# A change to a kernel

A Trainium2 kernel in raw Bass. Each change is traced through the code before it is run; then its result is given, and at the end why.

## The inputs

The reference program's inputs, by name, type and shape:

~~~text
L0_attn_x: float32 [2, 2048, 256]
L0_attn_w_attn: float32 [768, 256]
L0_attn_b_attn: float32 [768]
L0_attn_w_proj: float32 [256, 256]
L0_attn_b_proj: float32 [256]
L0_ffn_w_red: float32 [256, 16]
L0_ffn_wg: float32 [8, 16]
L0_ffn_w1: float32 [8, 256, 1024]
L0_ffn_b1: float32 [8, 1024]
L0_ffn_w2: float32 [8, 1024, 256]
L0_ffn_b2: float32 [8, 256]
L1_attn_mask: bool [4, 512]
L1_attn_W_qk: float32 [256, 1024]
L1_attn_W_v: float32 [256, 256]
L1_attn_W_out: float32 [256, 256]
L1_attn_b_out: float32 [256]
L1_attn_conv: float32 [8, 21]
L1_ffn_U1: float32 [256, 64]
L1_ffn_V1: float32 [64, 1024]
L1_ffn_b1: float32 [1024]
L1_ffn_U2: float32 [1024, 64]
L1_ffn_V2: float32 [64, 256]
L1_ffn_b2: float32 [256]
~~~

## The kernel

This version passes the check below. Parts that the changes do not touch are left out, as marked.

~~~python
from contextlib import ExitStack
import concourse.bass as bass
from concourse import mybir
F32 = mybir.dt.float32
BF16 = mybir.dt.bfloat16
I32 = mybir.dt.int32
ALU = mybir.AluOpType
ACT = mybir.ActivationFunctionType
AX = mybir.AxisListType
P = 128
CHUNK = 512
EPS = 1e-5
BIG = 1e30
def hold(engine, c):
    engine.sem_inc(c.passed, 1)
# ... lines 16 to 29 left out
def layernorm_transpose(nc, c, layer, X, XT):
    with ExitStack() as ctx:
        sb = lambda n, s, d=F32: ctx.enter_context(nc.sbuf_tensor(f"{layer}_{n}", s, d))
        sem = lambda n: c.sem(f"{layer}_{n}")
# ... lines 34 to 41 left out
        xt_ps = ctx.enter_context(nc.psum_tensor(f"{layer}_ln_xt_ps", [P, 2, 2, CHUNK], F32))
# ... lines 43 to 120 left out
def project_qkv0(nc, c, XT, w_attn, b_attn, QS0, KS0, V0):
    NH, HD = 16, 16
    C = NH * HD
    SCALE = HD ** -0.5
    with ExitStack() as ctx:
        sb = lambda n, s, d=F32: ctx.enter_context(nc.sbuf_tensor(n, s, d))
        sem = c.sem
# ... lines 128 to 138 left out
        proj_ps = ctx.enter_context(nc.psum_tensor("p0_proj", [P, 4, CHUNK], F32))
        v_ps = ctx.enter_context(nc.psum_tensor("p0_v_ps", [P, 4, CHUNK], F32))
# ... lines 141 to 243 left out
def experts_and_penalties(nc, c, XT, X, w_red, wg, w1, b1, w2, b2, QS0, KS0, FFQ, FFK):
    NB, T, NH, HD = 2, 2048, 16, 16
    ROWS = 6 * HD
    BUDGET = int(T * 0.2) - 1
    tri = lambda k: k * (k + 1) // 2
    ff_chunks = lambda b, q4, t: b * 40 + 4 * tri(q4) + t * (q4 + 1)
    blocks = lambda b, q4: b * 4 + q4
    NE, F, GD, D = 8, 1024, 16, 256
    NT = 32
    NF = F // P
    with ExitStack() as ctx:
        sb = lambda n, s, d=F32: ctx.enter_context(nc.sbuf_tensor(n, s, d))
        sem = c.sem
        ps = lambda n, s: ctx.enter_context(nc.psum_tensor(n, s, F32))
# ... lines 258 to 277 left out
        S = sb("s_S", [P, T])
        carry = sb("s_carry", [P, T])
        FF = sb("s_FF", [P, 4, T])
        FFT = sb("s_FFT", [P, T // P, CHUNK])
# ... lines 282 to 298 left out
        order_set, exp_done, y_scaled, y_added = sem("order_set"), sem("exp_done"), sem("y_scaled"), sem("y_added")
# ... lines 300 to 393 left out
        with nc.Block() as block:
            @block.sync
            def _(sp):
                with sp.Fori(0, NB) as b:
                    for q4 in range(4):
                        e, u, W = blocks(b, q4), q4 % 2, CHUNK * (q4 + 1)
# ... lines 400 to 412 left out
            def _(pool):
                pool.sem_inc(y_added, 2)
                pool.sem_inc(ff_free, 1)
                with pool.Fori(0, NB) as b:
                    for q4 in range(4):
# ... lines 418 to 449 left out
                        for t in range(4):
                            n_keys = (4 * q4 + t + 1) * P
# ... lines 452 to 463 left out
            def _(act):
                act.sem_inc(y_done, 1)
                with act.Fori(0, NB) as b:
                    for q4 in range(4):
# ... lines 468 to 484 left out
                        for J in range(4 * (q4 + 1)):
                            c0 = max(0, J - 4 * q4) * P
# ... lines 487 to 489 left out
            def _(pe):
# ... lines 491 to 494 left out
                with pe.Fori(0, NB) as b:
                    for q4 in range(4):
                        nch, nj = q4 + 1, 4 * (q4 + 1)
# ... lines 498 to 540 left out
                        pe.wait_ge(ff_final, (blocks(b, q4) + 1) * 4)
                        for J in range(nj):
                            if J >= 4:
                                pe.wait_ge(fft_done, b * 40 + 4 * tri(q4) + J - 3)
                            for t in range(max(0, J - 4 * q4), 4):
                                last = pe.transpose(y_ps[:, J % 4, t * P:(t + 1) * P], FF[:, t, J * P:(J + 1) * P], c.ident[:])
                            last.then_inc(fft_ready, 1)
                        pe.wait_ge(fft_done, b * 40 + 4 * tri(q4) + nj)
            @block.vector
            def _(dve):
                with dve.Fori(0, NB) as b:
                    for q4 in range(4):
                        nch = q4 + 1
                        bi = blocks(b, q4)
                        dve.wait_ge(ff_free, bi + 1)
                        for t in range(4):
                            for ch in range(nch):
                                n = ff_chunks(b, q4, t) + ch
                                k = t * nch + ch
# ... lines 560 to 562 left out
                                if have:
                                    dve.wait_ge(ff_done, n)
                                    old = slice(ch * CHUNK, ch * CHUNK + have)
                                    dve.tensor_tensor(FF[:, t, old], y_ps[:, 2 * (k % 2), 0:have], carry[:, old], ALU.add)
                                    m = dve.tensor_tensor(carry[:, old], y_ps[:, 2 * (k % 2) + 1, 0:have], carry[:, old], ALU.add)
                                if have < w:
                                    new = slice(ch * CHUNK + have, ch * CHUNK + w)
                                    dve.tensor_copy(FF[:, t, new], y_ps[:, 2 * (k % 2), have:w])
# ... lines 571 to 576 left out
                        dve.wait_ge(ff_masked, (bi + 1) * 4)
                        hold(dve, c)
                        with dve.Fori(0, NBIT) as i:
# ... lines 580 to 584 left out
                            for t in range(t0, 4):
                                n_keys = (4 * q4 + t + 1) * P
                                if t >= t0 + 2:
                                    dve.wait_ge(chain, v + t - t0)
                                dve.tensor_scalar((less, equal)[t % 2][:, 0:n_keys], FF[:, t, 0:n_keys], cand[:].bitcast(F32)[:, t:t + 1], 0.0,
                                                  ALU.is_lt, ALU.add, accum_out=below[:, t:t + 1]).then_inc(chain, 1)
# ... lines 591 to 594 left out
                            hold(dve, c)
# ... lines 596 to 598 left out
                        for t in range(t0, 4):
                            n_keys = (4 * q4 + t + 1) * P
                            th = thr[:].bitcast(F32)[:, t:t + 1]
                            v = s1 + (t - t0) * 7
                            dve.tensor_scalar(equal[:, 0:n_keys], FF[:, t, 0:n_keys], th, None, ALU.is_equal)
                            dve.tensor_scalar(less[:, 0:n_keys], FF[:, t, 0:n_keys], th, 0.0, ALU.is_lt, ALU.add,
                                              accum_out=below[:, t:t + 1]).then_inc(chain, 1)
                            dve.wait_ge(chain, v + 1)
                            dve.tensor_scalar(need[:, t:t + 1], below[:, t:t + 1], -1.0, float(BUDGET), ALU.mult, ALU.add).then_inc(chain, 1)
                            dve.tensor_tensor_scan(S[:, 0:n_keys], c.ones[:, 0:1].broadcast_to([P, n_keys]), equal[:, 0:n_keys], 0.0,
                                                   ALU.mult, ALU.add).then_inc(chain, 1)
                            dve.wait_ge(chain, v + 3)
                            dve.scalar_tensor_tensor(equal[:, 0:n_keys], S[:, 0:n_keys], need[:, t:t + 1], equal[:, 0:n_keys],
                                                     ALU.is_le, ALU.mult).then_inc(chain, 1)
                            dve.wait_ge(chain, v + 4)
                            dve.tensor_tensor(less[:, 0:n_keys], less[:, 0:n_keys], equal[:, 0:n_keys], ALU.add).then_inc(chain, 1)
                            dve.wait_ge(chain, v + 5)
                            dve.tensor_scalar(less[:, 0:n_keys], less[:, 0:n_keys], 0.5, BIG, ALU.is_lt, ALU.mult).then_inc(chain, 1)
                            dve.wait_ge(chain, v + 6)
                            dve.tensor_tensor(FF[:, t, 0:n_keys], FF[:, t, 0:n_keys], less[:, 0:n_keys], ALU.add).then_inc(chain, 1)
                            dve.wait_ge(chain, v + 7)
                        dve.sem_inc(kept, 1)
        with nc.Block() as block:
            @block.tensor
            def _(pe):
                for t in range(NT):
                    pe.transpose(h_ps[0:NE, t % 2, 0:P], gates[:, t, :], c.ident[:]).then_inc(gT_ready, 1)
                    pe.wait_ge(gT_done, t + 1)
                    if t >= 4:
                        pe.wait_ge(bias_done, t - 3)
                    pe.matmul(y_ps[:, t % 4, 0:D], gT[:, t % 2, :], b2_sb[:], start=True, stop=True).then_inc(bias_ready, 1)
            @block.scalar
            def _(act):
                for t in range(NT):
                    act.wait_ge(gT_ready, t + 1)
                    if t >= 2:
                        act.wait_ge(bias_ready, t - 1)
                    act.activation(gT[:, t % 2, :], h_ps[0:NE, t % 2, 0:P], ACT.Copy).then_inc(gT_done, 1)
            @block.vector
            def _(dve):
                for t in range(NT):
                    dve.wait_ge(bias_ready, t + 1)
                    dve.tensor_tensor(X[:, t, :], y_ps[:, t % 4, 0:D], X[:, t, :], ALU.add).then_inc(bias_done, 1)
def selective_attention(nc, c, QS0, KS0, V0, FFQ, FFK, Y0):
    NB, T, NH, HD = 2, 2048, 16, 16
# ... lines 644 to 669 stand in the diff
        max_ps = ps("a0_max_ps", [P, 2, CHUNK])
        t_ps = ps("a0_t_ps", [P, 4, CHUNK])
        pv_ps = ps("a0_pv_ps", [P, CHUNK])
# ... lines 673 to 847 stand in the diff
        sb = lambda n, s, d=F32: ctx.enter_context(nc.sbuf_tensor(f"{layer}_{n}", s, d))
        sem = lambda n: c.sem(f"{layer}_{n}")
        ps = lambda n, s: ctx.enter_context(nc.psum_tensor(f"{layer}_{n}", s, F32))
        w_in = sb("o_w_in", [P, 2, D])
        W = sb("o_W", [P, 2, D])
        bias_row = sb("o_bias", [P, D])
        y = sb("o_y", [P, 2, 4, D])
        yT = sb("o_yT", [P, 2, 2, CHUNK])
        t_ps = ps("o_t_ps", [P, 2, 2, CHUNK])
        o_ps = ps("o_o_ps", [P, 4, CHUNK])
        w_loaded, w_turned, w_ready, biased = sem("w_loaded"), sem("w_turned"), sem("w_ready"), sem("biased")
        y_loaded = [sem(f"y_loaded{u}") for u in range(2)]
        yT_ready, yT_done, o_ready, o_done = sem("yT_ready"), sem("yT_done"), sem("o_ready"), sem("o_done")
        Yf = Y.rearrange("b t f -> (b t) f")
        block = ctx.enter_context(nc.Block())
        @block.sync
        def _(sp):
            sp.dma_start(w_in[:], w.rearrange("(h p) n -> p h n", p=P)).then_inc(w_loaded, 16)
            sp.dma_start(bias_row[:], bias.rearrange("(a n) -> a n", a=1).broadcast_to([P, D])).then_inc(w_loaded, 16)
            with sp.Fori(0, 4) as it:
                for u in range(2):
                    ch = it * 2 + u
                    sp.wait_ge(yT_ready, ch + 1)
                    sp.dma_start(y[:, u], Yf[bass.ds(ch * CHUNK, CHUNK), :].rearrange("(t p) f -> p t f", p=P)).then_inc(y_loaded[u], 16)
        @block.gpsimd
        def _(pool):
            pool.wait_ge(w_loaded, 32)
            pool.tensor_tensor(X[:], X[:], bias_row[:].rearrange("p (a n) -> p a n", a=1).broadcast_to([P, 32, D]), ALU.add).then_inc(biased, 1)
        @block.scalar
        def _(act):
            act.sem_inc(yT_done, 1)
            act.wait_ge(w_turned, 1)
            if w_is_transposed:
                act.activation(W[:], o_ps[:, 0:2, 0:D], ACT.Copy).then_inc(w_ready, 1)
            else:
                act.activation(W[:], w_in[:], ACT.Copy).then_inc(w_ready, 1)
            with act.Fori(0, 4) as it:
                for u in range(2):
# ... lines 886 to 888 left out
                    act.activation(yT[:, u], t_ps[:, u], ACT.Copy).then_inc(yT_done, 1)
        @block.tensor
        def _(pe):
# ... lines 892 to 894 left out
            for out_half in range(2):
                for in_half in range(2):
                    m = pe.transpose(o_ps[:, in_half, out_half * P:(out_half + 1) * P],
                                     w_in[:, out_half, in_half * P:(in_half + 1) * P], c.ident[:])
            m.then_inc(w_turned, 1)
            pe.wait_ge(w_ready, 1)
            with pe.Fori(0, 4) as it:
                for u in range(2):
# ... lines 903 to 905 left out
                    for half in range(2):
                        for t in range(4):
                            m = pe.transpose(t_ps[:, u, half, t * P:(t + 1) * P], y[:, u, t, half * P:(half + 1) * P], c.ident[:])
# ... lines 909 to 911 left out
                    for t in range(4):
                        for half in range(2):
                            m = pe.matmul(o_ps[:, t, 0:D], yT[:, u, half, t * P:(t + 1) * P], W[:, half, :], start=(half == 0), stop=(half == 1))
                    m.then_inc(o_ready, 1)
        @block.vector
        def _(dve):
            dve.sem_inc(o_done, 1)
            dve.wait_ge(biased, 1)
            with dve.Fori(0, 8) as ch:
                dve.wait_ge(o_ready, ch + 1 + 1)
                dve.tensor_tensor(X[:, bass.ds(ch * 4, 4), :], o_ps[:, :, 0:D], X[:, bass.ds(ch * 4, 4), :], ALU.add).then_inc(o_done, 1)
def project_qkv1(nc, c, XT, W_qk, W_v, QA1, KA1, V1):
    NH, DQ, DV, D = 8, 64, 32, 256
    SCALE = DQ ** -0.5
    with ExitStack() as ctx:
        sb = lambda n, s, d=F32: ctx.enter_context(nc.sbuf_tensor(n, s, d))
        sem = c.sem
        ps = lambda n, s: ctx.enter_context(nc.psum_tensor(n, s, F32))
        wqk = sb("p1_wqk", [P, 2, 2 * NH * DQ])
# ... lines 931 to 943 left out
        def _(pool):
            pool.dma_start(wqk[:], W_qk.rearrange("(h p) n -> p h n", p=P)).then_inc(w_loaded, 16)
            pool.dma_start(wv[:], W_v.rearrange("(h p) n -> p h n", p=P)).then_inc(w_loaded, 16)
            with pool.Fori(0, 4) as it:
                for u in range(2):
                    ch = it * 2 + u
                    pool.wait_ge(v_ready, ch + 1)
                    pool.dma_start(xt[:, u, :, :], XT[bass.ds(ch, 1), :, :, :].rearrange("a p h t -> (a p) h t")).then_inc(xt_loaded[u], 16)
        @block.sync
        def _(sp):
            with sp.Fori(0, 4) as it:
                for u in range(2):
                    ch = it * 2 + u
                    b, t0 = ch // 4, (ch % 4) * CHUNK
                    for m in range(8):
                        sp.wait_ge(full_ready, ch * 8 + m + 1 + 1)
                        dst = QA1 if m < 4 else KA1
                        sp.dma_start(dst[bass.ds(b * NH + 2 * (m % 4), 2), 0:DQ, bass.ds(t0, CHUNK)], full[:, m, :]).then_inc(full_stored[m], 16)
# ... lines 962 to 990 left out
        def _(pe):
            pe.wait_ge(w_loaded, 32)
            pe.sem_inc(v_ready, 2)
            with pe.Fori(0, 4) as it:
                for u in range(2):
                    ch = it * 2 + u
                    pe.wait_ge(xt_loaded[u], it * 16 + 16)
                    for m in range(8):
# ... lines 999 to 1002 left out
                        for half in range(2):
                            last = pe.matmul(proj_ps[:, m % 4, :], wqk[:, half, m * P:(m + 1) * P], xt[:, u, half, :],
# ... lines 1005 to 1007 left out
                    for t in range(4):
                        for half in range(2):
                            last = pe.matmul(v_ps[:, t, 0:D], xt[:, u, half, t * P:(t + 1) * P], wv[:, half, :],
                                             start=(half == 0), stop=(half == 1))
                    last.then_inc(v_ready, 1)
BAND = 9
BW = P + 2 * BAND
def bias_operands(nc, c, conv, QA1, KA1, EXT, BQ, BK):
    NH, NT, T, NREL = 8, 16, 2048, 21
    L = BW + P - 1
    FAR = (L - NREL) // 2
    with ExitStack() as ctx:
        sb = lambda n, s, d=F32: ctx.enter_context(nc.sbuf_tensor(n, s, d))
        sem = c.sem
# ... lines 1022 to 1025 left out
        before = sb("b_before", [NT, T])
        after = sb("b_after", [NT, T])
# ... lines 1028 to 1066 left out
        def _(dve):
# ... lines 1068 to 1083 left out
            first, last = slice(0, BAND), slice(P + BAND, BW)
# ... lines 1085 to 1087 left out
def relative_attention(nc, c, QA1, KA1, V1, BQ, BK, Y1):
    NB, T, NH, DQ, DV = 2, 2048, 8, 64, 32
    NT = T // P
    SR, ONE, KR = DQ + NT, 96, 97
    GH = 4
    NG = NH // GH
    NS = NG * 4
    NCH = T // CHUNK
    MC = 16 * NCH
    B2, R2 = 96, 112
    with ExitStack() as ctx:
        sb = lambda n, s, d=F32: ctx.enter_context(nc.sbuf_tensor(n, s, d))
        sem = c.sem
        ps = lambda n, s: ctx.enter_context(nc.psum_tensor(n, s, F32))
        kg = sb("a1_kg", [P, NG, GH, T])
        qg = sb("a1_qg", [P, 2, GH, CHUNK])
        ks = sb("a1_ks", [P, 2, GH, T], BF16)
        qs = sb("a1_qs", [P, 2, GH, CHUNK], BF16)
        vg = sb("a1_vg", [P, NG, NT, GH, DV])
        bq = sb("a1_bq", [P, GH, BW])
        bk = sb("a1_bk", [P, NG, GH, BW])
        part_max = sb("a1_part_max", [P, GH * 4, NCH])
        neg_max = sb("a1_neg_max", [P, GH * 4])
        nmT = sb("a1_nmT", [GH * 4, P])
        probs = sb("a1_probs", [P, 2, GH, CHUNK])
        total = sb("a1_total", [P, GH, CHUNK])
        oT = sb("a1_oT", [P, 2, CHUNK])
        recip = sb("a1_recip", [P, 4, GH])
        y = sb("a1_y", [P, 4, GH, DV])
        max_ps = ps("a1_max_ps", [P, 2, CHUNK])
        t_ps = ps("a1_t_ps", [P, 4, CHUNK])
        pv_ps = ps("a1_pv_ps", [P, 2, CHUNK])
        fixed_set, bq_loaded, max_ready, max_done, nm_ready, nm_turned, nm_copied, rows_loaded = (
            sem("fixed_set"), sem("bq_loaded"), sem("max_ready"), sem("max_done"), sem("nm_ready"), sem("nm_turned"),
            sem("nm_copied"), sem("rows_loaded"))
# ... lines 1123 to 1126 left out
        t_ready, exp_done, added, pv_done, o_copied, o_turned, y_steps, y_stored = (
            sem("t_ready"), sem("exp_done"), sem("added"), sem("pv_done"), sem("o_copied"), sem("o_turned"), sem("y_steps"), sem("y_stored"))
# ... lines 1129 to 1142 left out
        def _(sp):
            sp.sem_inc(y_stored, 16)
            sp.wait_ge(fixed_set, 5)
            with sp.Fori(0, NB) as b:
# ... lines 1147 to 1158 left out
                def store_y(s):
                    sp.wait_ge(y_steps, (b * NS + s) * 2 + 2 + 1)
                    sp.dma_start(Y1[bass.ds(b, 1), (s % 4) * CHUNK:(s % 4 + 1) * CHUNK, (s // 4) * GH * DV:(s // 4 + 1) * GH * DV].rearrange("a (t p) f -> (a p) t f", p=P),
                                 y[:].rearrange("p t h e -> p t (h e)")).then_inc(y_stored, 16)
# ... lines 1163 to 1212 left out
                def maxima_rows(s):
                    act.wait_ge(nm_turned, b * NS + s + 1)
                    act.activation(nmT[:], max_ps[0:GH * 4, 0, 0:P], ACT.Copy).then_inc(nm_copied, 1)
                    act.wait_ge(nm_copied, b * NS + s + 1)
                    act.dma_start(qg[ONE:KR, s % 2].rearrange("o h (t p) -> o (h t) p", p=P), nmT[:]).then_inc(rows_loaded, 16)
# ... lines 1218 to 1247 left out
                def max_chunk(s, k):
                    gi, g, q4 = b * NS + s, s // 4, s % 4
                    h, t, ch = k // (4 * NCH), k // NCH % 4, k % NCH
                    if k == 0:
                        pe.wait_ge(q_high, (gi + 1) * 4)
                        pe.wait_ge(q_mid, gi + 1)
                        pe.wait_ge(bq_loaded, (b * NG + g + 1) * 16)
                        pe.wait_ge(y_steps, b * NS * 2 + 2 * max(0, s - 1) + 1)
                    if k % MC % (4 * NCH) == 0 and q4 == 0:
                        pe.wait_ge(k_high, (b * NG + g) * 3 * GH + 3 * h + 3)
                        pe.wait_ge(k_mid, (b * NG + g) * 2 * GH + 2 * h + 2)
                    if k >= 2:
                        pe.wait_ge(max_done, gi * MC + k - 1)
                    i0 = (4 * q4 + t) * P
                    near = [x for x in pieces(i0 - BAND, i0 + P + BAND, 0, T) if x[0] // CHUNK == ch]
                    keys = slice(ch * CHUNK, (ch + 1) * CHUNK)
                    pe.matmul(max_ps[:, k % 2, :], qs[:, 0, h, t * P:(t + 1) * P], ks[:, 0, h, keys], start=True, stop=False)
                    m = pe.matmul(max_ps[:, k % 2, :], qs[0:R2, 1, h, t * P:(t + 1) * P], ks[0:R2, 1, h, keys], start=False, stop=not near)
                    for lo, hi in near:
                        off = i0 - BAND
                        m = pe.matmul(max_ps[:, k % 2, lo - ch * CHUNK:hi - ch * CHUNK], c.ident[:], bq[:, h, lo - off:hi - off],
                                      start=False, stop=True)
                    m.then_inc(max_ready, 1)
                def turn_maxima(s):
                    pe.wait_ge(nm_ready, b * NS + s + 1 + 1)
                    pe.transpose(max_ps[0:GH * 4, 0, 0:P], neg_max[:], c.ident[:]).then_inc(nm_turned, 1)
                def scores(s, J, slots=()):
                    slots = list(slots)
                    gi, g, q4, u = b * NS + s, s // 4, s % 4, s % 2
                    near = list(pieces(J * P - BAND, J * P + P + BAND, q4 * CHUNK, (q4 + 1) * CHUNK))
                    for h in range(GH):
                        if h % 2 == 0 and (J or s):
                            pe.wait_ge(exp_done, (gi * NT + J - 1) * 2 + h // 2 + 1)
                        m = pe.matmul(t_ps[:, h, :], kg[0:KR, g, h, J * P:(J + 1) * P], qg[0:KR, u, h, :], start=True, stop=not near)
                        for lo, hi in near:
                            off, q0 = J * P - BAND, q4 * CHUNK
                            m = pe.matmul(t_ps[:, h, lo - q0:hi - q0], c.ident[:], bk[:, g, h, lo - off:hi - off], start=False, stop=True)
                        if h % 2 == 1:
                            m.then_inc(t_ready, 1)
                        if slots:
                            max_chunk(s + 1, slots.pop(0))
                    return slots
# ... lines 1290 to 1295 left out
                def turn_outputs(s):
                    pe.wait_ge(o_copied, b * NS + s + 1 + 1)
                    pe.wait_ge(y_steps, (b * NS + s) * 2 + 1)
                    for half in range(2):
                        for t in range(4):
                            m = pe.transpose(max_ps[:, half, t * P:(t + 1) * P], oT[:, half, t * P:(t + 1) * P], c.ident[:])
                    m.then_inc(o_turned, 1)
# ... lines 1303 to 1348 left out
                def maxima(s):
                    gi, g = b * NS + s, s // 4
                    if s % 4 == 0:
                        k_rest(g, 0)
                    for k in range(MC):
                        h, t, ch = k // (4 * NCH), k // NCH % 4, k % NCH
                        if s % 4 == 0 and k % (4 * NCH) == 2 * NCH and h + 1 < GH:
                            k_rest(g, h + 1)
                        dve.wait_ge(max_ready, gi * MC + k + 1)
                        dve.tensor_reduce(part_max[:, h * 4 + t, ch:ch + 1], max_ps[:, k % 2, :], AX.X, ALU.max).then_inc(max_done, 1)
                    dve.wait_ge(max_done, (gi + 1) * MC)
                    dve.tensor_reduce(neg_max[:], part_max[:], AX.X, ALU.max, negate=True).then_inc(nm_ready, 1)
                def outputs(s):
                    gi = b * NS + s
                    dve.wait_ge(o_turned, gi + 1)
                    turned = lambda half: max_ps[:, half, :].rearrange("p (t h e) -> p t h e", t=4, h=GH)
                    dve.reciprocal(recip[:], turned(1)[:, :, :, 0]).then_inc(y_steps, 1)
                    dve.wait_ge(y_steps, gi * 2 + 1 + 1)
                    dve.wait_ge(y_stored, (gi + 1) * 16)
                    dve.tensor_tensor(y[:], turned(0), recip[:].rearrange("p t (h a) -> p t h a", a=1).broadcast_to([P, 4, GH, DV]),
                                      ALU.mult).then_inc(y_steps, 1)
# ... lines 1370 to 1378 left out
def lowrank_ffn(nc, c, XT, X, U1, V1w, b1, U2, V2, b2):
    D, R, F = 256, 64, 1024
    NF = F // P
    with ExitStack() as ctx:
        sb = lambda n, s, d=F32: ctx.enter_context(nc.sbuf_tensor(n, s, d))
        sem = c.sem
        ps = lambda n, s: ctx.enter_context(nc.psum_tensor(n, s, F32))
# ... lines 1386 to 1464 left out
def build(nc, x, w_attn, b_attn, w_proj, b_proj, w_red, wg, w1, b1, w2, b2,
          W_qk, W_v, W_out, b_out, conv, U1, V1w, fb1, U2, V2, fb2, out):
    scratch = lambda n, s, d=F32: nc.dram_tensor(n, s, d, kind="Internal").ap()
    XT = scratch("XT", (8, P, 2, CHUNK))
    QS0 = scratch("QS0", (32, 96, 2048), BF16)
    KS0 = scratch("KS0", (32, 96, 2048), BF16)
    V0 = scratch("V0", (2, P, 16, 16, 32))
    FFQ = scratch("FFQ", (8, P, 4, 2048))
    FFK = scratch("FFK", (8, P, 16, CHUNK))
    Y0 = scratch("Y0", (2, 2048, 256))
# ... lines 1475 to 1484 left out
        sb = lambda n, s, d=F32: ctx.enter_context(nc.sbuf_tensor(n, s, d))
        class c:
            ident = sb("ident", [P, P])
            ident_bf = sb("ident_bf", [P, P], BF16)
            before = sb("before", [P, P])
            ones = sb("ones", [P, P])
        taken = []
        c.stage = 0
        def sem(name):
            taken.append(nc.alloc_semaphore(name=f"s{c.stage}_{name}"))
            return taken[-1]
        c.sem = sem
        c.passed = ctx.enter_context(nc.semaphore("passed"))
        X = sb("X", [P, 32, 256])
# ... lines 1499 to 1545 left out
~~~

## The check

Each version is built for the chip and then run in the instruction-level simulator with its race detector on. The run must end, and the outputs must be finite and agree with the reference within bounds. A version can fail by a data race, a semaphore race, a deadlock, NaN or inf, wrong values, a read of memory that it has not written, or a refusal by the build. The simulator fills memory that was never written with NaN and refuses most reads of bytes that still belong to an earlier tile. The race detector takes semaphore waits and drains, with what follows from them, as order. Queue order serves between TensorE's matmuls and transposes, except in the row-tile case below; on another engine it does not order a compute instruction's write after an earlier compute instruction's read, whatever the distance. It also counts as data races, when nothing orders them, two engines on one PSUM bank and 32-partition quadrant, reads included; two matmuls from different row tiles of one tiling mode into one bank and quadrant; and two Pool instructions in which different Q7 cores both read or both write the same 16 partitions, the cores being counted from each operand's start partition. A wait on an engine's compute instruction covers its earlier compute instructions. Most reads of SBUF or PSUM bytes last written under another tensor's name are refused, padding included.

## Change 1, to the kernel above

~~~diff
--- before.py
+++ after.py
@@ -644,26 +644,27 @@
     ROWS = 6 * HD
     KR = ROWS + 3
     NG, GH = 4, 4
+    NS = 4 * NG
+    NKB = 3
     tri = lambda k: k * (k + 1) // 2
-    groups = lambda b, q4, g: b * 16 + q4 * 4 + g
-    max_chunks = lambda b, q4, g: b * 640 + 64 * tri(q4) + g * (16 * (q4 + 1))
-    key_steps = lambda b, q4, g: b * 160 + 16 * tri(q4) + g * (4 * (q4 + 1))
-    blocks = lambda b, q4: b * 4 + q4
+    max_chunks = lambda b, s: b * 640 + 64 * tri(s // 4) + (s % 4) * 16 * (s // 4 + 1)
+    key_steps = lambda b, s: b * 160 + 16 * tri(s // 4) + (s % 4) * 4 * (s // 4 + 1)
     with ExitStack() as ctx:
         sb = lambda n, s, d=F32: ctx.enter_context(nc.sbuf_tensor(n, s, d))
         sem = c.sem
         ps = lambda n, s: ctx.enter_context(nc.psum_tensor(n, s, F32))
         FF = sb("a0_FF", [P, 4, T])
         FFT = sb("a0_FFT", [P, T // P, CHUNK])
-        kg = sb("a0_kg", [P, 2, GH, T], BF16)
-        qg = sb("a0_qg", [P, 2, GH, CHUNK], BF16)
+        kg = sb("a0_kg", [P, NKB, GH, T], BF16)
+        qg = sb("a0_qg", [P, NKB, GH, CHUNK], BF16)
         vg = sb("a0_vg", [P, 2, T // P, GH, 2 * HD])
         part_max = sb("a0_part_max", [P, GH * 4, 4])
         neg_max = sb("a0_neg_max", [P, GH * 4])
         nm_rest = sb("a0_nm_rest", [P, GH * 4])
-        nm_parts = sb("a0_nm_parts", [P, GH * 4, 3], BF16)
+        nm_parts = sb("a0_nm_parts", [P, 3, GH * 4], BF16)
+        nmT = sb("a0_nmT", [3 * GH * 4, P], BF16)
         trash = sb("a0_trash", [P, 2, CHUNK])
-        probs = sb("a0_probs", [P, 2, GH, CHUNK])
+        probs = sb("a0_probs", [P, 3, GH, CHUNK])
         oT = sb("a0_oT", [P, CHUNK])
         recip = sb("a0_recip", [P, 4, GH])
         y = sb("a0_y", [P, 4, GH, HD])
@@ -673,175 +674,242 @@
         tr_ps = ps("a0_tr_ps", [P, CHUNK])
         ff_loaded, fft_loaded = sem("ff_loaded"), sem("fft_loaded")
         ones_set = sem("ones_set")
-        g_loaded = [sem(f"g_loaded{u}") for u in range(2)]
-        max_ready, max_done, nm_steps, nm_ready, rows_ready, rows_done = (
-            sem("max_ready"), sem("max_done"), sem("nm_steps"), sem("nm_ready"), sem("rows_ready"), sem("rows_done"))
+        qk_loaded = [sem(f"qk_loaded{u}") for u in range(NKB)]
+        v_loaded = [sem(f"v_loaded{u}") for u in range(2)]
+        max_ready, max_done, nm_steps, nm_ready, nm_turned, nm_copied, rows_loaded = (
+            sem("max_ready"), sem("max_done"), sem("nm_steps"), sem("nm_ready"), sem("nm_turned"), sem("nm_copied"), sem("rows_loaded"))
         t_ready, t_added, exp_done, pv_done = sem("t_ready"), sem("t_added"), sem("exp_done"), sem("pv_done")
-        o_copied, o_turned, y_steps, y_stored, y_free = sem("o_copied"), sem("o_turned"), sem("y_steps"), sem("y_stored"), sem("y_free")
+        o_copied, o_turned, y_steps, y_stored = sem("o_copied"), sem("o_turned"), sem("y_steps"), sem("y_stored")
+        qk_count = lambda b, s: (b * len(range(s % NKB, NS, NKB)) + s // NKB + 1) * 32
+        v_count = lambda b, s: (b * (NS // 2) + s // 2 + 1) * 16
         block = ctx.enter_context(nc.Block())
+        def slots(s):
+            places = 2 * (4 * (s // 4 + 1) - 1)
+            taken = 0
+            for place in range(places):
+                n = 2 if place < 2 else 1
+                yield range(taken, taken + n)
+                taken += n
         @block.gpsimd
         def _(pool):
-            pool.sem_inc(y_free, 1)
             with pool.Fori(0, NB) as b:
                 for q4 in range(4):
-                    bi = blocks(b, q4)
-                    pool.wait_ge(y_steps, bi * 8 + 1)
+                    bi = b * 4 + q4
+                    pool.wait_ge(t_added, key_steps(b, 4 * q4) * 2 + 1)
                     hold(pool, c)
                     if q4:
                         pool.dma_start(FFT[:, 0:4 * q4, :], FFK[bass.ds(bi, 1), :, 0:4 * q4, :].rearrange("a p j q -> (a p) j q")).then_inc(fft_loaded, 16)
                     for t in range(4):
                         pool.dma_start(FFT[:, 4 * q4 + t, t * P:CHUNK], FFK[bass.ds(bi, 1), :, 4 * q4 + t, t * P:CHUNK].rearrange("a p q -> (a p) q")).then_inc(fft_loaded, 16)
-                    with pool.Fori(0, NG) as g:
-                        pool.wait_ge(y_steps, groups(b, q4, g) * 2 + 2 + 1)
-                        pool.dma_start(Y0[bass.ds(b, 1), q4 * CHUNK:(q4 + 1) * CHUNK, bass.ds(g * GH * HD, GH * HD)].rearrange("a (t p) f -> (a p) t f", p=P),
-                                       y[:].rearrange("p t h e -> p t (h e)")).then_inc(y_stored, 16)
-                        pool.wait_ge(y_stored, (groups(b, q4, g) + 1) * 16)
-                        pool.sem_inc(y_free, 1)
-            pool.wait_ge(y_stored, NB * 16 * 16)
         @block.sync
         def _(sp):
+            sp.sem_inc(y_stored, 16)
             with sp.Fori(0, NB) as b:
-                for q4 in range(4):
-                    W = CHUNK * (q4 + 1)
-                    bi = blocks(b, q4)
-                    sp.wait_ge(nm_ready, bi * 4 + 1)
+                def load_qk(s):
+                    q4, u, h, W = s // 4, s % NKB, b * NH + (s % 4) * GH, CHUNK * (s // 4 + 1)
+                    sp.wait_ge(pv_done, b * NS + max(0, s - 2) + 1)
+                    sp.dma_start(kg[0:ROWS, u, :, 0:W], KS0[bass.ds(h, GH), :, 0:W].rearrange("h r t -> r h t")).then_inc(qk_loaded[u], 16)
+                    sp.dma_start(qg[0:ROWS, u, :, :], QS0[bass.ds(h, GH), :, q4 * CHUNK:(q4 + 1) * CHUNK].rearrange("h r t -> r h t")).then_inc(qk_loaded[u], 16)
+                def load_v(s):
+                    q4, g, u = s // 4, s % 4, s % 2
+                    sp.wait_ge(pv_done, b * NS + max(0, s - 1) + 1)
+                    sp.dma_start(vg[:, u, 0:4 * (q4 + 1)], V0[bass.ds(b, 1), :, 0:4 * (q4 + 1), g * GH:(g + 1) * GH, :].rearrange("a p j h e -> (a p) j h e")).then_inc(v_loaded[u], 16)
+                def load_penalties(q4):
+                    sp.wait_ge(nm_ready, b * NS + 4 * q4 + 1)
                     for t in range(4):
                         n_keys = (4 * q4 + t + 1) * P
-                        sp.dma_start(FF[:, t, 0:n_keys], FFQ[bass.ds(bi, 1), :, t, 0:n_keys].rearrange("a p k -> (a p) k")).then_inc(ff_loaded, 16)
-                    with sp.Fori(0, NG // 2) as g2:
-                        for u in range(2):
-                            g = g2 * 2 + u
-                            h = b * NH + g * GH
-                            sp.wait_ge(pv_done, groups(b, q4, g) + 1)
-                            sp.dma_start(kg[0:ROWS, u, :, 0:W], KS0[bass.ds(h, GH), :, 0:W].rearrange("h r t -> r h t")).then_inc(g_loaded[u], 16)
-                            sp.dma_start(qg[0:ROWS, u, :, :], QS0[bass.ds(h, GH), :, q4 * CHUNK:(q4 + 1) * CHUNK].rearrange("h r t -> r h t")).then_inc(g_loaded[u], 16)
-                            sp.dma_start(vg[:, u, 0:4 * (q4 + 1)], V0[bass.ds(b, 1), :, 0:4 * (q4 + 1), bass.ds(g * GH, GH), :].rearrange("a p j h e -> (a p) j h e")).then_inc(g_loaded[u], 16)
+                        sp.dma_start(FF[:, t, 0:n_keys], FFQ[bass.ds(b * 4 + q4, 1), :, t, 0:n_keys].rearrange("a p k -> (a p) k")).then_inc(ff_loaded, 16)
+                def store_y(s):
+                    q4, g = s // 4, s % 4
+                    sp.wait_ge(y_steps, (b * NS + s) * 2 + 2 + 1)
+                    sp.dma_start(Y0[bass.ds(b, 1), q4 * CHUNK:(q4 + 1) * CHUNK, g * GH * HD:(g + 1) * GH * HD].rearrange("a (t p) f -> (a p) t f", p=P),
+                                 y[:].rearrange("p t h e -> p t (h e)")).then_inc(y_stored, 16)
+                load_qk(0)
+                load_penalties(0)
+                load_qk(1)
+                load_v(0)
+                for s in range(NS):
+                    if s % 4 == 3 and s + 1 < NS:
+                        load_penalties(s // 4 + 1)
+                    if s + 2 < NS:
+                        load_qk(s + 2)
+                    if s + 1 < NS:
+                        load_v(s + 1)
+                    if s > 0:
+                        store_y(s - 1)
+                store_y(NS - 1)
+            sp.wait_ge(y_stored, (NB * NS + 1) * 16)
         @block.scalar
         def _(act):
             act.sem_inc(o_copied, 1)
             with act.Fori(0, NB) as b:
-                for q4 in range(4):
-                    with act.Fori(0, NG // 2) as g2:
-                        for u in range(2):
-                            g = g2 * 2 + u
-                            gi = groups(b, q4, g)
-                            act.wait_ge(rows_ready, gi + 1)
-                            act.activation(qg[ROWS:KR, u, :, :], t_ps[0:3, :, :], ACT.Copy).then_inc(rows_done, 1)
-                            for J in range(4 * (q4 + 1)):
-                                c0 = max(0, J - 4 * q4) * P
-                                act.wait_ge(t_added, (key_steps(b, q4, g) + J) * 2 + 2)
-                                act.activation(probs[:, J % 2, :, c0:CHUNK], probs[:, J % 2, :, c0:CHUNK], ACT.Exp).then_inc(exp_done, 1)
-                            act.wait_ge(pv_done, gi + 3)
-                            act.activation(oT[:], pv_ps[:], ACT.Copy).then_inc(o_copied, 1)
+                def maxima_rows(s):
+                    act.wait_ge(nm_turned, b * NS + s + 1)
+                    act.activation(nmT[:], tr_ps[0:3 * GH * 4, 0:P], ACT.Copy).then_inc(nm_copied, 1)
+                    act.wait_ge(nm_copied, b * NS + s + 1)
+                    act.dma_start(qg[ROWS:KR, s % NKB].rearrange("r h (t p) -> r (h t) p", p=P), nmT[:]).then_inc(rows_loaded, 16)
+                def copy_outputs(s):
+                    act.wait_ge(pv_done, b * NS + s + 1 + 1)
+                    act.activation(oT[:], pv_ps[:], ACT.Copy).then_inc(o_copied, 1)
+                for s in range(NS):
+                    q4, g, nj = s // 4, s % 4, 4 * (s // 4 + 1)
+                    if s > 0:
+                        copy_outputs(s - 1)
+                    if g == 0:
+                        maxima_rows(s)
+                    for J in range(nj):
+                        c0 = max(0, J - 4 * q4) * P
+                        act.wait_ge(t_added, (key_steps(b, s) + J) * 2 + 2 + 1)
+                        act.activation(probs[:, J % 3, :, c0:CHUNK], probs[:, J % 3, :, c0:CHUNK], ACT.Exp).then_inc(exp_done, 1)
+                        if J == nj - 2 and g < 3:
+                            maxima_rows(s + 1)
+                copy_outputs(NS - 1)
         @block.tensor
         def _(pe):
-            pe.sem_inc(pv_done, 2)
+            pe.sem_inc(pv_done, 1)
             pe.wait_ge(ones_set, 1)
             with pe.Fori(0, NB) as b:
-                for q4 in range(4):
-                    nch, nj = q4 + 1, 4 * (q4 + 1)
-                    with pe.Fori(0, NG // 2) as g2:
-                        for u in range(2):
-                            g = g2 * 2 + u
-                            gi = groups(b, q4, g)
-                            pe.wait_ge(g_loaded[u], (blocks(b, q4) * 2 + g2 + 1) * 48)
-                            k = 0
-                            for h in range(GH):
-                                for t in range(4):
-                                    n_keys = (4 * q4 + t + 1) * P
-                                    for ch in range(nch):
-                                        w = min(CHUNK, n_keys - ch * CHUNK)
-                                        if k >= 2:
-                                            pe.wait_ge(max_done, max_chunks(b, q4, g) + k - 1)
-                                        pe.matmul(max_ps[:, k % 2, 0:w], qg[0:ROWS, u, h, t * P:(t + 1) * P],
-                                                  kg[0:ROWS, u, h, ch * CHUNK:ch * CHUNK + w], start=True, stop=True).then_inc(max_ready, 1)
-                                        k += 1
-                            pe.wait_ge(nm_ready, gi + 1 + 1)
-                            for h in range(GH):
-                                for t in range(4):
-                                    last = pe.matmul(t_ps[0:3, h, t * P:(t + 1) * P], nm_parts[:, h * 4 + t, :], c.ident_bf[:], start=True, stop=True)
-                            last.then_inc(rows_ready, 1)
-                            pe.wait_ge(rows_done, gi + 1)
-                            def scores(J):
-                                c0 = max(0, J - 4 * q4) * P
-                                for h in range(GH):
-                                    if h % 2 == 0 and J >= 1:
-                                        pe.wait_ge(t_added, (key_steps(b, q4, g) + J - 1) * 2 + h // 2 + 1)
-                                    m = pe.matmul(t_ps[:, h, c0:CHUNK], kg[0:KR, u, h, J * P:(J + 1) * P], qg[0:KR, u, h, c0:CHUNK],
-                                                  start=True, stop=True)
-                                    if h % 2 == 1:
-                                        m.then_inc(t_ready, 1)
-                            scores(0)
-                            for J in range(nj):
-                                c0 = max(0, J - 4 * q4) * P
-                                if J + 1 < nj:
-                                    scores(J + 1)
-                                pe.wait_ge(exp_done, key_steps(b, q4, g) + J + 1)
-                                if J == 0:
-                                    pe.wait_ge(o_copied, gi + 1)
-                                for h in range(GH):
-                                    m = pe.matmul(pv_ps[32 * h:32 * h + 32, c0:CHUNK], vg[:, u, J, h, :], probs[:, J % 2, h, c0:CHUNK],
-                                                  start=(J == 0), stop=(J == nj - 1), tile_position=(0, 32 * h))
-                                if J == nj - 1:
-                                    m.then_inc(pv_done, 1)
-                            pe.wait_ge(o_copied, gi + 1 + 1)
-                            pe.wait_ge(y_steps, gi * 2 + 1)
-                            for t in range(4):
-                                m = pe.transpose(tr_ps[:, t * P:(t + 1) * P], oT[:, t * P:(t + 1) * P], c.ident[:])
-                            m.then_inc(o_turned, 1)
+                def max_chunk(s, k):
+                    q4, nch, u = s // 4, s // 4 + 1, s % NKB
+                    h, t, ch = k // (4 * nch), k // nch % 4, k % nch
+                    w = min(CHUNK, (4 * q4 + t + 1) * P - ch * CHUNK)
+                    if k == 0:
+                        pe.wait_ge(qk_loaded[u], qk_count(b, s))
+                    if k >= 2:
+                        pe.wait_ge(max_done, max_chunks(b, s) + k - 1)
+                    pe.matmul(max_ps[:, k % 2, 0:w], qg[0:ROWS, u, h, t * P:(t + 1) * P],
+                              kg[0:ROWS, u, h, ch * CHUNK:ch * CHUNK + w], start=True, stop=True).then_inc(max_ready, 1)
+                def max_pairs(s, pairs):
+                    for p in pairs:
+                        if 2 * p < 16 * (s // 4 + 1):
+                            max_chunk(s, 2 * p)
+                            max_chunk(s, 2 * p + 1)
+                def turn_maxima(s):
+                    pe.wait_ge(nm_ready, b * NS + s + 1 + 1)
+                    pe.wait_ge(y_steps, (b * NS + (s if s % 4 == 0 else s - 1)) * 2 + 1)
+                    pe.matmul(tr_ps[0:3 * GH * 4, 0:P], nm_parts[:].rearrange("p c h -> p (c h)"), c.ident_bf[:], start=True, stop=True).then_inc(nm_turned, 1)
+                def scores(s, J, half):
+                    q4, u = s // 4, s % NKB
+                    c0 = max(0, J - 4 * q4) * P
+                    pe.wait_ge(t_added, (key_steps(b, s) + J - 1) * 2 + half + 1 + 1 if J else key_steps(b, s) * 2 + 1)
+                    for h in (2 * half, 2 * half + 1):
+                        m = pe.matmul(t_ps[:, h, c0:CHUNK], kg[0:KR, u, h, J * P:(J + 1) * P], qg[0:KR, u, h, c0:CHUNK],
+                                      start=True, stop=True)
+                    m.then_inc(t_ready, 1)
+                def product(s, J):
+                    q4, nj = s // 4, 4 * (s // 4 + 1)
+                    c0 = max(0, J - 4 * q4) * P
+                    pe.wait_ge(exp_done, key_steps(b, s) + J + 1)
+                    if J == 0:
+                        pe.wait_ge(v_loaded[s % 2], v_count(b, s))
+                        pe.wait_ge(o_copied, b * NS + s + 1)
+                    for h in range(GH):
+                        m = pe.matmul(pv_ps[32 * h:32 * h + 32, c0:CHUNK], vg[:, s % 2, J, h, :], probs[:, J % 3, h, c0:CHUNK],
+                                      start=(J == 0), stop=(J == nj - 1), tile_position=(0, 32 * h))
+                    if J == nj - 1:
+                        m.then_inc(pv_done, 1)
+                def turn_outputs(s):
+                    pe.wait_ge(o_copied, b * NS + s + 1 + 1)
+                    for t in range(4):
+                        m = pe.transpose(tr_ps[:, t * P:(t + 1) * P], oT[:, t * P:(t + 1) * P], c.ident[:])
+                    m.then_inc(o_turned, 1)
+                for s in range(NS):
+                    g, nj = s % 4, 4 * (s // 4 + 1)
+                    if g == 0:
+                        for p in range(8 * (s // 4 + 1)):
+                            max_pairs(s, (p,))
+                            if s > 0 and p == 0:
+                                product(s - 1, nj - 4 - 1)
+                            if s > 0 and p == 3:
+                                turn_outputs(s - 1)
+                        turn_maxima(s)
+                    pe.wait_ge(rows_loaded, (b * NS + s + 1) * 16)
+                    scores(s, 0, 0)
+                    scores(s, 0, 1)
+                    if g > 0:
+                        product(s - 1, nj - 1)
+                    place = slots(s)
+                    if g < 3:
+                        max_pairs(s + 1, (0,))
+                    for J in range(nj):
+                        for half in range(2):
+                            if J + 1 < nj:
+                                scores(s, J + 1, half)
+                                if g < 3:
+                                    max_pairs(s + 1, (p + 1 for p in next(place)))
+                        if J == 0 and g > 0:
+                            turn_outputs(s - 1)
+                        if J > 0:
+                            product(s, J - 1)
+                        if J == nj - 2 and g < 3:
+                            turn_maxima(s + 1)
+                product(NS - 1, 15)
+                turn_outputs(NS - 1)
         @block.vector
         def _(dve):
             dve.sem_inc(y_steps, 1)
             dve.sem_inc(nm_ready, 1)
+            dve.sem_inc(t_added, 1)
             dve.memset(kg[ROWS:P, :, :, :], 1.0).then_inc(ones_set, 1)
             with dve.Fori(0, NB) as b:
-                for q4 in range(4):
-                    nch, nj = q4 + 1, 4 * (q4 + 1)
-                    bi = blocks(b, q4)
-                    dve.wait_ge(ff_loaded, (bi + 1) * 64)
+                def max_chunk(s, k):
+                    q4, nch = s // 4, s // 4 + 1
+                    h, t, ch = k // (4 * nch), k // nch % 4, k % nch
+                    w = min(CHUNK, (4 * q4 + t + 1) * P - ch * CHUNK)
+                    dve.wait_ge(max_ready, max_chunks(b, s) + k + 1)
+                    if k >= 2:
+                        dve.wait_ge(max_done, max_chunks(b, s) + k - 1)
                     hold(dve, c)
-                    with dve.Fori(0, NG // 2) as g2:
-                        for u in range(2):
-                            g = g2 * 2 + u
-                            gi = groups(b, q4, g)
-                            k = 0
-                            for h in range(GH):
-                                for t in range(4):
-                                    for ch in range(nch):
-                                        w = min(CHUNK, (4 * q4 + t + 1) * P - ch * CHUNK)
-                                        dve.wait_ge(max_ready, max_chunks(b, q4, g) + k + 1)
-                                        if k >= 2:
-                                            dve.wait_ge(max_done, max_chunks(b, q4, g) + k - 1)
-                                        hold(dve, c)
-                                        dve.tensor_tensor_reduce(trash[:, k % 2, 0:w], max_ps[:, k % 2, 0:w], FF[:, t, ch * CHUNK:ch * CHUNK + w],
-                                                                 1.0, -BIG, ALU.subtract, ALU.max,
-                                                                 accum_out=part_max[:, h * 4 + t, ch:ch + 1]).then_inc(max_done, 1)
-                                        k += 1
-                            dve.wait_ge(max_done, max_chunks(b, q4, g) + k)
-                            dve.tensor_reduce(neg_max[:], part_max[:, :, 0:nch], AX.X, ALU.max, negate=True).then_inc(nm_steps, 1)
-                            dve.wait_ge(nm_steps, gi * 4 + 1)
-                            dve.tensor_copy(nm_parts[:, :, 0], neg_max[:]).then_inc(nm_steps, 1)
-                            dve.wait_ge(nm_steps, gi * 4 + 2)
-                            dve.tensor_tensor(nm_rest[:], neg_max[:], nm_parts[:, :, 0], ALU.subtract).then_inc(nm_steps, 1)
-                            dve.wait_ge(nm_steps, gi * 4 + 3)
-                            dve.tensor_copy(nm_parts[:, :, 1], nm_rest[:]).then_inc(nm_steps, 1)
-                            dve.wait_ge(nm_steps, gi * 4 + 4)
-                            dve.tensor_tensor(nm_parts[:, :, 2], nm_rest[:], nm_parts[:, :, 1], ALU.subtract).then_inc(nm_ready, 1)
-                            dve.wait_ge(fft_loaded, b * 19 * 16 + (4 * (q4 + 1) + q4) * 16)
-                            for J in range(nj):
-                                c0 = max(0, J - 4 * q4) * P
-                                ks = key_steps(b, q4, g) + J
-                                for half in range(2):
-                                    dve.wait_ge(t_ready, ks * 2 + half + 1)
-                                    dve.tensor_tensor(probs[:, J % 2, 2 * half:2 * half + 2, c0:CHUNK], t_ps[:, 2 * half:2 * half + 2, c0:CHUNK],
-                                                      FFT[:, J:J + 1, c0:CHUNK].broadcast_to([P, 2, CHUNK - c0]), ALU.subtract).then_inc(t_added, 1)
-                            dve.wait_ge(o_turned, gi + 1)
-                            turned = tr_ps[:].rearrange("p (t h e) -> p t h e", t=4, h=GH)
-                            dve.reciprocal(recip[:], turned[:, :, :, HD]).then_inc(y_steps, 1)
-                            dve.wait_ge(y_steps, gi * 2 + 1 + 1)
-                            dve.wait_ge(y_free, gi + 1)
-                            dve.tensor_tensor(y[:], turned[:, :, :, 0:HD], recip[:].rearrange("p t (h a) -> p t h a", a=1).broadcast_to([P, 4, GH, HD]),
-                                              ALU.mult).then_inc(y_steps, 1)
+                    dve.tensor_tensor_reduce(trash[:, k % 2, 0:w], max_ps[:, k % 2, 0:w], FF[:, t, ch * CHUNK:ch * CHUNK + w],
+                                             1.0, -BIG, ALU.subtract, ALU.max,
+                                             accum_out=part_max[:, h * 4 + t, ch:ch + 1]).then_inc(max_done, 1)
+                def maxima(s):
+                    gi = b * NS + s
+                    dve.wait_ge(max_done, max_chunks(b, s) + 16 * (s // 4 + 1))
+                    dve.tensor_reduce(neg_max[:], part_max[:, :, 0:s // 4 + 1], AX.X, ALU.max, negate=True).then_inc(nm_steps, 1)
+                    dve.wait_ge(nm_steps, gi * 4 + 1)
+                    dve.tensor_copy(nm_parts[:, 0], neg_max[:]).then_inc(nm_steps, 1)
+                    dve.wait_ge(nm_steps, gi * 4 + 2)
+                    dve.tensor_tensor(nm_rest[:], neg_max[:], nm_parts[:, 0], ALU.subtract).then_inc(nm_steps, 1)
+                    dve.wait_ge(nm_steps, gi * 4 + 3)
+                    dve.tensor_copy(nm_parts[:, 1], nm_rest[:]).then_inc(nm_steps, 1)
+                    dve.wait_ge(nm_steps, gi * 4 + 4)
+                    dve.tensor_tensor(nm_parts[:, 2], nm_rest[:], nm_parts[:, 1], ALU.subtract).then_inc(nm_ready, 1)
+                def outputs(s):
+                    gi = b * NS + s
+                    dve.wait_ge(o_turned, gi + 1)
+                    turned = tr_ps[:].rearrange("p (t h e) -> p t h e", t=4, h=GH)
+                    dve.reciprocal(recip[:], turned[:, :, :, HD]).then_inc(y_steps, 1)
+                    dve.wait_ge(y_steps, gi * 2 + 1 + 1)
+                    dve.wait_ge(y_stored, (gi + 1) * 16)
+                    dve.tensor_tensor(y[:], turned[:, :, :, 0:HD], recip[:].rearrange("p t (h a) -> p t h a", a=1).broadcast_to([P, 4, GH, HD]),
+                                      ALU.mult).then_inc(y_steps, 1)
+                for s in range(NS):
+                    q4, g, nj = s // 4, s % 4, 4 * (s // 4 + 1)
+                    if g == 0:
+                        dve.wait_ge(ff_loaded, (b * 4 + q4 + 1) * 64)
+                        for k in range(16 * (q4 + 1)):
+                            max_chunk(s, k)
+                            if s > 0 and k == 15:
+                                outputs(s - 1)
+                        maxima(s)
+                        dve.wait_ge(fft_loaded, b * 19 * 16 + (4 * (q4 + 1) + q4) * 16)
+                    place = slots(s)
+                    for J in range(nj):
+                        c0 = max(0, J - 4 * q4) * P
+                        for half in range(2):
+                            dve.wait_ge(t_ready, (key_steps(b, s) + J) * 2 + half + 1)
+                            dve.tensor_tensor(probs[:, J % 3, 2 * half:2 * half + 2, c0:CHUNK], t_ps[:, 2 * half:2 * half + 2, c0:CHUNK],
+                                              FFT[:, J:J + 1, c0:CHUNK].broadcast_to([P, 2, CHUNK - c0]), ALU.subtract).then_inc(t_added, 1)
+                            if J + 1 < nj and g < 3:
+                                for p in next(place):
+                                    max_chunk(s + 1, 2 * p)
+                                    max_chunk(s + 1, 2 * p + 1)
+                        if J == 1 and g > 0:
+                            outputs(s - 1)
+                        if J == nj - 2 and g < 3:
+                            maxima(s + 1)
+                outputs(NS - 1)
 def project_out(nc, c, layer, Y, X, w, bias, w_is_transposed):
     D = 256
     with ExitStack() as ctx:
~~~

### Trace

1. The diff, hunk by hunk.
- Constants: `NS`, `NKB = 3`; `max_chunks` and `key_steps` are re-indexed by `s` in 0..15.
- SBUF: `kg` and `qg` get 3 slots, `nm_parts` becomes [P, 3, 16], `nmT` [48, P] bf16 is new, `probs` goes from 2 slots to 3.
- Semaphores: `g_loaded` splits into `qk_loaded[3]` and `v_loaded[2]`; `nm_turned`, `nm_copied`, `rows_loaded` replace the rows pair; `y_free` goes.
- Pool: keeps only the FFT loads, gated by `t_added`. SP: all other loads and the Y0 stores.
- ACT: copies the maxima rows through `tr_ps` and DMAs them into `qg[96:99]`; exp on slot `J % 3`.
- PE: software pipeline; the maxima of s+1 run between the scores of s, and the last product of s-1 comes after the first scores of s.
- DVE: matching order, with `outputs(s - 1)` delayed.

2. Space, bytes per partition. FF 32768, FFT 32768, kg 49152, qg 12288, vg 16384, part_max 256, neg_max 64, nm_rest 64, nm_parts 96, nmT 256, trash 4096, probs 24576, oT 2048, recip 64, y 1024: 175904. The passing `relative_attention` has kg 65536, qg 16384, ks 32768, qs 8192, vg 16384, bq 2336, bk 4672, part_max 256, neg_max 64, nmT 512, probs 16384, total 8192, oT 4096, recip 64, y 2048: 177888. With X 32768 and the visible constants 1792, the changed stage needs 210464 of about 212,800. It fits, and lies below a stage that already fits over the same base.

3. Slot reuse of `kg`/`qg`. `load_qk(3)` waits `pv_done >= 2`. The initial 1 plus product(0) gives 2, so slot 0 is free. `load_qk(15)` waits 14, which is products 0..12; slot 0 was last used by s=12. `load_v(s)` waits s, which is products 0..s-2. Both close. The `qk_count` values at s=0, 3, 15 (b=0) are 32, 64, 192: six loads of slot 0 with 32 each. Closed.

4. Rows of maxima. `nm_parts` viewed as 48 columns gives row c*16 + h*4 + t; `nmT` [48, 128] goes to `qg[96:99]` as [3, 16, 128], in the same linear order. The matmul has bf16 operands and fp32 output into `tr_ps[0:48]`; legal. The copy is waited on by `nm_copied` before the DMA, and the PE waits `rows_loaded` at (b*16+s+1)*16. The kg rows 96..98 hold ones from the memset, gated by `ones_set`. Closed.

5. Is `tr_ps` shared safely? For g=0, `turn_outputs(s-1)` runs, DVE runs `outputs(s-1)`, and `turn_maxima(s)` waits `y_steps >= (b*16+s)*2+1`, which is that output done. For g<3, `turn_maxima(s+1)` waits the same count, reached at J=1. The later transpose waits `o_copied` of s, and ACT issues that copy after the `tr_ps` copy of `maxima_rows(s+1)`; a wait on it covers the earlier one. Closed.

6. Max chunks and deadlock, s=0 to s+1=1, nj=4. `slots(0)` has 6 places giving pairs (0,1), (2,3), 4, 5, 6, 7: eight pairs, 16 chunks. PE does pair 0 first, then pairs 1,2 after scores(0,1,0). Chunk 4 waits `max_done` 3 and chunk 5 waits 4, which is pair 1, done by DVE at its place 0. Pair 3 waits pair 2, done by DVE at place 1 after t_ready of (0,0,1), already issued. `turn_maxima(1)` follows at J=2, where DVE runs `maxima(1)`. No cycle appears. SP at s=3 waits `nm_ready >= 5`, met during s=2. Closed.

7. `probs` slots inside a group. DVE writes slot `J % 3` after `t_ready` of (s,J). PE issues scores(s,J) in iteration J-1, after product(s,J-3) of iteration J-2. For J=3: scores(0,3) comes in iteration 2, and product(0,0) was issued in iteration 1. Slot 0 is free, since a wait on the PE covers its earlier instructions. Closed.

8. `probs` slots between groups: does the same hold when s goes from 0 to 1? With nj=4 the last step J=3 uses slot 3 % 3 = 0, and the first step of s=1 uses slot 0 too. PE order at the seam: iteration 3 of s=0 issues product(0,2); then for s=1 `pe.wait_ge(rows_loaded, 32)`, `scores(1,0,0)`, `scores(1,0,1)`, and only then `product(s - 1, nj - 1)`, which reads `probs[:, 0, h, 384:512]`.
DVE waits `t_ready >= (key_steps(0,1) + 0)*2 + 0 + 1` = 4*2+1 = 9, given by scores(1,0,0), and then writes `probs[:, 0, 0:2, 0:512]`. Columns 384..511 of heads 0 and 1 are still to be read by product(0,3), which PE issues after the increment to 9. Nothing DVE has waited on covers that product.

9. Could another wait order it? Between the add of (0,3,1) and this write DVE executes nothing that waits: `J == 1` and `J == nj - 2` are false at J=3, and `outputs(0)` comes only after J=1 of s=1. PE's own wait before scores(1,0,0) is `t_added >= key_steps*2 + 1` = 9, adds only. The ACT side is also open: exp of (0,3) waits `t_added >= 9`, the same count, and rewrites slot 0 columns 384..511. `rows_loaded` does not cover it, because ACT issues `maxima_rows(1)` after J=2, before exp of J=3. So the DVE write is unordered with both ACT's exp and PE's product.

10. Other seams. nj=8: last slot 7 % 3 = 1 against slot 0, and step 1 of the next group comes after the product; clean. nj=12: last slot 2; clean. nj=16: 15 % 3 = 0, the same collision. At block changes PE runs product(s-1) during the g=0 maxima, before the scores, so those seams are clean.

11. Remaining: `y` is overwritten after `y_stored >= (gi+1)*16`, with the initial 16 making the last store required; FF reload waits `nm_ready`; FFT reload waits all `t_added`. Each closes.

12. The first fault is the write of `probs` slot 0 for s=1, J=0, against exp and product of s=0, J=3. It is missing an ordering on every schedule and is met in the first block. Wrong values could follow, but the race detector should report first. The forecast is a data race.

Verdict before the run: it fails with a data race (chance of passing: 3 in 100).

### Result

The version failed with a data race.

~~~text
RaceCondition: Single-core race (core 0)
WRITE(a0_probs) without proper synchronization with prior op READ(a0_probs) which is PE instruction #3968, but this WRITE is only synchronized with PE instructions through #3965.
Prior Instruction I-7947 :  PE Matmult wait:S[s3_exp_done]>=R[PE_tmp_7934] out=[dt.float32@a0_pv_ps_set+384:[[512, 32], [1, 128]]] in=[dt.float32@a0_probs_set+384:[[6144, 128], [1, 128]], dt.float32@a0_vg_set+384:[[4096, 128], [1, 32]]] start_tensor_calc=False stop_tensor_calc=True tile_size=(128, 32) tile_position=(0, 0) 
Current Instruction I-13853 : DVE TensorTensor wait:S[s3_t_ready]>=R[DVE_tmp_13850] out=[dt.float32@a0_probs_set:[[6144, 128], [1, 1024]]] in=[dt.float32@a0_t_ps_set:[[2048, 128], [1, 1024]], dt.float32@a0_FFT_set:[[8192, 128], [0, 2], [1, 512]]] op=AluOpType.subtract  update:S[s3_t_added]++1
~~~

## Trying a fix

Step 8 found it: PE #3968, head 0's Matmult over a0_probs columns 384 to 511, is product(0, 3), behind the scores, through #3965, that the DVE write waits on. The slot must follow the running key step; step 10's nj=16 seams need the same.

~~~diff
--- before.py
+++ after.py
@@ -761,5 +761,6 @@
                         c0 = max(0, J - 4 * q4) * P
                         act.wait_ge(t_added, (key_steps(b, s) + J) * 2 + 2 + 1)
-                        act.activation(probs[:, J % 3, :, c0:CHUNK], probs[:, J % 3, :, c0:CHUNK], ACT.Exp).then_inc(exp_done, 1)
+                        v = (key_steps(0, s) + J) % 3
+                        act.activation(probs[:, v, :, c0:CHUNK], probs[:, v, :, c0:CHUNK], ACT.Exp).then_inc(exp_done, 1)
                         if J == nj - 2 and g < 3:
                             maxima_rows(s + 1)
@@ -805,5 +806,5 @@
                         pe.wait_ge(o_copied, b * NS + s + 1)
                     for h in range(GH):
-                        m = pe.matmul(pv_ps[32 * h:32 * h + 32, c0:CHUNK], vg[:, s % 2, J, h, :], probs[:, J % 3, h, c0:CHUNK],
+                        m = pe.matmul(pv_ps[32 * h:32 * h + 32, c0:CHUNK], vg[:, s % 2, J, h, :], probs[:, (key_steps(0, s) + J) % 3, h, c0:CHUNK],
                                       start=(J == 0), stop=(J == nj - 1), tile_position=(0, 32 * h))
                     if J == nj - 1:
@@ -900,5 +901,5 @@
                         for half in range(2):
                             dve.wait_ge(t_ready, (key_steps(b, s) + J) * 2 + half + 1)
-                            dve.tensor_tensor(probs[:, J % 3, 2 * half:2 * half + 2, c0:CHUNK], t_ps[:, 2 * half:2 * half + 2, c0:CHUNK],
+                            dve.tensor_tensor(probs[:, (key_steps(0, s) + J) % 3, 2 * half:2 * half + 2, c0:CHUNK], t_ps[:, 2 * half:2 * half + 2, c0:CHUNK],
                                               FFT[:, J:J + 1, c0:CHUNK].broadcast_to([P, 2, CHUNK - c0]), ALU.subtract).then_inc(t_added, 1)
                             if J + 1 < nj and g < 3:
~~~

With running slots, each score is issued after the product three key steps earlier, which waited on its exp, so t_ready covers both readers, seams included. At the turn of b, step 159 and the next step 0 share slot 0, but product(15, 15) precedes those scores. Space, waits and counts stay as they were. The remaining risk is a later fault that this race hid; the recounted waits on tr_ps, nm_parts, kg and y show none. Chance of passing: 88 in 100.

The patched version passed the check.

The check confirms the three edited `probs` lines together; no run tested one alone, and the patched version was not run on a chip. The patch cures the fault: a last-step slot is no longer the next step's slot within b. It adds no wait and gives up no overlap. "The slot must follow the running key step" is too strong: issuing `product(s - 1, nj - 1)` before the scores would serve too, losing that overlap.

## Why change 1 failed

A slot reused across engines, as `probs` is here, needs a wait that covers its last reader; the rule comes from the code and the message. An index that restarts per group is sure to keep two uses of a slot three key steps apart only inside the group.

Before the change, PE issued a group's last product and its transposes before any score of the next group, and DVE waited on `o_turned` between them. That protected the slot.

A chip could give wrong values: the Trainium skill's architecture page calls unsynced concurrent access a real hazard, and DVE may overwrite step 3's probabilities before exp or product.

The trace in hindsight. The forecast before the first run was right; steps 8 and 9 decided it.
Step 6 is false in "Chunk 4 waits `max_done` 3 and chunk 5 waits 4": `max_chunks(0, 1)` is 16, so the values are 19 and 20, and 19 covers only chunks 0 to 2 of s=1. Its conclusion of no cycle stands.
Step 5's "reached at J=1" holds for g = 1 and 2 only; at g = 0 DVE reaches that count earlier, for s = 4, 8 and 12 in the `outputs(s - 1)` that it runs during the maxima. Its conclusion stands.
The sums of step 2, the slot tables of step 10 and the counts of steps 3, 8 and 9 recount correctly.
The patched version settles the doubts on space, deadlock and `tr_ps` for the checker. Step 9's second race, ACT's exp against the DVE write, and step 10's nj=16 collision are not named by the message; the patched version has neither, by the same running slot.

To carry over. When software pipelining moves the last consumer of one group behind the first producers of the next, work out the ring slot across the seam for every group length; an index that restarts per group is unsafe where a step of the next group takes a slot whose last consumer no wait of the writer covers, as here where the last and first steps share a slot.
